# A change to a kernel

A Trainium2 kernel in raw Bass for eight cores. Each change is traced through the code before it is run; then its result is given, and at the end why.

## The inputs

From the reference program:

~~~python
kernel_name = 'mk_sandwich_d1_jaxref_2048_1ad3da'
def setup_inputs(seed: int = 0):
    np.random.seed(seed)
    _w = jnp.asarray
    def _L0_attn_setup():
        import jax, jax.numpy as jnp
        import numpy as np
        HIDDEN_DIM = 2048
        NUM_HEADS = 16
        HEAD_DIM = HIDDEN_DIM // NUM_HEADS
        key = jax.random.key(seed)
        ks = jax.random.split(key, 5)
        B, S, D = (1, 2048, HIDDEN_DIM)
        scale = 1.0 / np.sqrt(D)
        return {'x': jax.random.normal(ks[0], (B, S, D), dtype=jnp.float32), 'w_q': jax.random.normal(ks[1], (D, D), dtype=jnp.float32) * scale, 'w_k': jax.random.normal(ks[2], (D, D), dtype=jnp.float32) * scale, 'w_v': jax.random.normal(ks[3], (D, D), dtype=jnp.float32) * scale, 'w_o': jax.random.normal(ks[4], (D, D), dtype=jnp.float32) * scale}
    _L0_attn_in = _L0_attn_setup()
    def _L0_ffn_setup():
        import jax, jax.numpy as jnp
        import numpy as np
        DIM_IN = 2048
        DIM_HIDDEN = 8192
        key = jax.random.key(seed)
        k_x, k_g, k_u, k_d = jax.random.split(key, 4)
        s_in = 1.0 / np.sqrt(DIM_IN)
        s_hid = 1.0 / np.sqrt(DIM_HIDDEN)
        x = jax.random.normal(k_x, (4, 2048, DIM_IN), dtype=jnp.float32)
        w_gate = jax.random.uniform(k_g, (DIM_HIDDEN, DIM_IN), jnp.float32, -s_in, s_in)
        w_up = jax.random.uniform(k_u, (DIM_HIDDEN, DIM_IN), jnp.float32, -s_in, s_in)
        w_down = jax.random.uniform(k_d, (DIM_IN, DIM_HIDDEN), jnp.float32, -s_hid, s_hid)
        return {'x': x, 'w_gate': w_gate, 'w_up': w_up, 'w_down': w_down}
    _L0_ffn_in = _L0_ffn_setup()
    _d = {
        "L0_attn_x": _L0_attn_in["x"],
        "L0_attn_w_q": _L0_attn_in["w_q"],
        "L0_attn_w_k": _L0_attn_in["w_k"],
        "L0_attn_w_v": _L0_attn_in["w_v"],
        "L0_attn_w_o": _L0_attn_in["w_o"],
        "L0_ffn_w_gate": _L0_ffn_in["w_gate"],
        "L0_ffn_w_up": _L0_ffn_in["w_up"],
        "L0_ffn_w_down": _L0_ffn_in["w_down"],
    }
    _x0 = _d["L0_attn_x"]
    _d["L0_attn_x"] = jax.random.normal(jax.random.fold_in(jax.random.key(seed), 1), (4, 2048, 2048), dtype=_x0.dtype)
    del _x0
    return _d
~~~

## The kernel

This version passes the check below.

~~~python
import contextlib
import numpy as np
import concourse.bass as bass
import concourse.mybir as mybir
from concourse.bass_utils import run_bass_kernel_spmd
F32 = mybir.dt.float32
BF16 = mybir.dt.bfloat16
U8 = mybir.dt.uint8
AF = mybir.ActivationFunctionType
ALU = mybir.AluOpType
D = 2048
S = 2048
NQ = 1024
H = 16
NKC = 16
NTC = 16
NQC = 8
NHC = 64
EPS = 1e-5
QK = float(np.float32(1.0) / np.float32(np.sqrt(128.0)))
SH = 3.0
LN1T_O = 0
VT_O = 65536
OT_O = 131072
W_O = 163840
R_O = W_O + 12288
C_O = R_O + 34816
class Ctr:
    __slots__ = ("s", "n")
    def __init__(self, s):
        self.s = s
        self.n = 0
class Buf:
    __slots__ = ("h", "wid")
    def __init__(self, h, wid):
        self.h = h
        self.wid = wid
    def __call__(self, off, *dims):
        return bass.AP(self.h, off, [[self.wid, 128]] + [list(d) for d in dims])
    def r(self, off, n):
        return bass.AP(self.h, off, [[self.wid, 128], [1, n]])
def build_nc():
    nc = bass.Bass("TRN2", target_bir_lowering=False)
    xb = nc.dram_tensor("xb", [S, D], F32, kind="ExternalInput").ap()
    wq = nc.dram_tensor("wq", [H, 128, D], F32, kind="ExternalInput").ap()
    wk = nc.dram_tensor("wk", [H, 128, D], F32, kind="ExternalInput").ap()
    wv = nc.dram_tensor("wv", [4, 4, 128, D], F32, kind="ExternalInput").ap()
    wo = nc.dram_tensor("wo", [NKC, 128, D], F32, kind="ExternalInput").ap()
    wg = nc.dram_tensor("wg", [NHC, 128, D], F32, kind="ExternalInput").ap()
    wu = nc.dram_tensor("wu", [NHC, 128, D], F32, kind="ExternalInput").ap()
    wd = nc.dram_tensor("wd", [4, 16, 128, D], F32, kind="ExternalInput").ap()
    idn = nc.dram_tensor("idn", [128, 128], F32, kind="ExternalInput").ap()
    x2s = nc.dram_tensor("x2s", [NQ, D], F32).ap()
    out = nc.dram_tensor("out", [NQ, D], F32, kind="ExternalOutput").ap()
    es = contextlib.ExitStack()
    def at(name, off, wid, dt):
        with contextlib.ExitStack() as st:
            if off:
                st.enter_context(nc.sbuf_tensor("pad_" + name, [128, off], U8))
            h = st.enter_context(nc.sbuf_tensor(name, [128, wid], dt))
        return Buf(h, wid)
    PS = Buf(es.enter_context(nc.psum_tensor("ps", [128, 4096], F32)), 4096)
    LN1T = at("ln1t", LN1T_O, 32768, BF16)
    VT = at("vt", VT_O, 32768, BF16)
    OT = at("ot", OT_O, 16384, BF16)
    XS = at("xs", OT_O, 6144, F32)
    XN = at("xn", OT_O + 24576, 4096, BF16)
    W = at("w", W_O, 6144, BF16)
    WV = at("wvs", R_O, 16384, BF16)
    KT = at("kt", R_O, 4096, BF16)
    QT = at("qt", R_O + 8192, 2048, BF16)
    PT = at("pt", R_O + 12288, 5120, BF16)
    TA = at("ta", R_O + 22528, 1024, BF16)
    TB = at("tb", R_O + 24576, 1024, BF16)
    RB = at("rb", R_O + 26624, 1024, BF16)
    REC = at("rec", R_O + 28672, 512, F32)
    PVC = at("pvc", R_O + 30720, 1024, F32)
    TC0 = at("tc0", OT_O + 30720, 1024, BF16)
    IDENT = at("ident", C_O, 128, BF16)
    ONES = at("ones", C_O + 256, 128, BF16)
    ST = at("st", C_O + 512, 48, F32)
    MV = at("mv", C_O + 704, 8, F32)
    SDV = at("sdv", C_O + 736, 8, F32)
    FS = at("fs", C_O + 768, 192, F32)
    KON = at("kon", C_O + 1536, 2, F32)
    WO = [at("wo0", VT_O, 8192, BF16), at("wo1", VT_O + 16384, 8192, BF16),
          at("wo2", VT_O + 32768, 8192, BF16)]
    WOL = [at("wo12", W_O + 8192, 2048, BF16), at("wo13", W_O, 2048, BF16),
           at("wo14", LN1T_O + 12288, 2048, BF16), at("wo15", W_O + 4096, 2048, BF16)]
    XR = at("xr", LN1T_O + 16384, 6144, F32)
    XN3 = at("xn3", LN1T_O + 40960, 6144, BF16)
    TT = at("tt", LN1T_O + 53248, 2048, F32)
    LN3T = at("ln3t", R_O, 16384, BF16)
    WE = [at("we%d" % i, W_O + 4096 * i, 2048, BF16) for i in range(3)]
    WE += [at("we%d" % (3 + i), OT_O + 4096 * i, 2048, BF16) for i in range(3)]
    WX = [at("wx%d" % i, LN1T_O + 4096 * i, 2048, BF16) for i in range(3)]
    SIL = at("sil", OT_O + 12288, 2048, F32)
    RING = at("ring", OT_O, 16384, BF16)
    GA = at("ga", VT_O, 32768, BF16)
    GB = at("gb", LN1T_O, 32768, BF16)
    FO = at("fo", R_O, 12288, BF16)
    X2 = [at("x2_0", R_O + 24576, 2048, F32), at("x2_1", W_O, 2048, F32)]
    X2 += [at("x2_%d" % (2 + i), VT_O + 8192 * i, 2048, F32) for i in range(6)]
    def G(hc, off, n):
        return GA.r(1024 * hc + off, n) if hc < 32 else GB.r(1024 * (hc - 32) + off, n)
    def C(name):
        return Ctr(es.enter_context(nc.semaphore(name)))
    ops = {"t": [], "v": [], "s": [], "g": [], "y": []}
    past = {}
    def op(e, f, ctr=None, k=1):
        if ctr is None:
            ops[e].append(f)
            return None
        ctr.n += k
        ops[e].append(lambda eng, f=f, s=ctr.s, k=k: f(eng).then_inc(s, k))
        return ctr, ctr.n
    def wt(e, *toks):
        for tok in toks:
            if tok is None:
                continue
            c, v = tok
            if past.get((e, c), 0) >= v:
                continue
            past[(e, c)] = v
            ops[e].append(lambda eng, s=c.s, v=v: eng.wait_ge(s, v))
    def dma(e, dst, src, ctr):
        return op(e, lambda eng: eng.dma_start(dst, src), ctr, 16)
    def mm(dst, lhsT, rhs, start, stop, ctr=None):
        return op("t", lambda e: e.matmul(dst, lhsT, rhs, start=start, stop=stop), ctr)
    def act(dst, src, fn, ctr, bias=0.0, scale=1.0):
        return op("s", lambda e: e.activation(dst, src, fn, bias=bias, scale=scale), ctr)
    def copy_s(dst, src, ctr):
        return op("s", lambda e: e.activation(dst, src, AF.Copy), ctr)
    def tadd(dst, a, b, ctr):
        def f(e):
            with nc.allow_low_precision("bf16 softmax denominator tree"):
                return e.tensor_tensor(dst, a, b, ALU.add)
        return op("v", f, ctr)
    dI = C("dI")
    vK = C("vK")
    k_ident = dma("g", IDENT.r(0, 128), idn[:, :], dI)
    op("v", lambda e: e.memset(ONES.r(0, 128), 1.0))
    op("v", lambda e: e.memset(KON.r(0, 1), EPS))
    k_const = op("v", lambda e: e.memset(KON.r(1, 1), -SH), vK)
    wt("s", k_const)
    EPSC = KON.r(0, 1)
    NEGSH = KON.r(1, 1)
    dX = [C("dX%d" % i) for i in range(3)]
    dWV = [[C("dWV%d%d" % (i, c)) for c in range(4)] for i in range(2)]
    dW = [C("dW%d" % i) for i in range(3)]
    vB = C("vB")
    vM = C("vM")
    sSD = C("sSD")
    vRS = C("vRS")
    vXN = C("vXN")
    tT = C("tT")
    sT = C("sT")
    tV = C("tV")
    sV = C("sV")
    tG = C("tG")
    x_in, aggr, xnorm, xt_pe, lnt = {}, {}, {}, {}, {}
    bank_free = {b: None for b in range(8)}
    def x_load(tc):
        if tc >= 3:
            wt("y", xnorm[tc - 3])
        x_in[tc] = dma("y", XS.r((tc % 3) * 2048, 2048), xb[tc * 128:(tc + 1) * 128, :], dX[tc % 3])
    def row_aggr(p):
        wt("v", (vB, vB.n))
        return op("v", lambda e: e.bn_aggr(MV.r(p * 2, 2), ST.r(p * 24, 24)), vM)
    def row_rstd(p, tok):
        wt("s", tok)
        sd = act(SDV.r(p * 2, 1), MV.r(p * 2 + 1, 1), AF.Sqrt, sSD, bias=EPSC)
        wt("v", sd)
        rs = op("v", lambda e: e.reciprocal(SDV.r(p * 2 + 1, 1), SDV.r(p * 2, 1)), vRS)
        wt("v", rs)
        return rs
    def x_stats(tc):
        p, sl = tc % 2, tc % 3
        wt("v", x_in[tc], aggr.get(tc - 2))
        for c in range(4):
            op("v", lambda e, c=c: e.bn_stats(ST.r(p * 24 + c * 6, 6), XS.r(sl * 2048 + c * 512, 512)), vB)
        aggr[tc] = row_aggr(p)
    def x_norm(tc):
        p, sl = tc % 2, tc % 3
        row_rstd(p, aggr[tc])
        if tc >= 2:
            wt("v", xt_pe[tc - 2])
        xnorm[tc] = op("v", lambda e: e.tensor_scalar(
            XN.r(p * 2048, 2048), XS.r(sl * 2048, 2048), MV.r(p * 2, 1), SDV.r(p * 2 + 1, 1),
            ALU.subtract, ALU.mult), vXN)
    def x_transpose(tc):
        if tc == 0:
            wt("t", k_ident)
        wt("t", xnorm[tc])
        for q in range(4):
            wt("t", bank_free[q])
            for i in range(4):
                kc = 4 * q + i
                tok = mm(PS.r(q * 512 + i * 128, 128), XN.r((tc % 2) * 2048 + kc * 128, 128),
                         IDENT.r(0, 128), True, True, tT if i == 3 else None)
            wt("s", tok)
            bank_free[q] = copy_s(LN1T(4 * q * 2048 + tc * 128, (2048, 4), (1, 128)),
                                  PS(q * 512, (128, 4), (1, 128)), sT)
        xt_pe[tc] = tok
        lnt[tc] = bank_free[3]
    wv_in = {}
    def wv_load(g):
        for c in range(4):
            if g >= 2:
                wt("g", v_pe[(NTC - 1, g - 2)])
            wv_in[(g, c)] = dma("g", WV.r((g % 2) * 8192 + c * 2048, 2048), wv[g, c, :, :], dWV[g % 2][c])
    v_pe = {}
    v_sb = {}
    v_n = [0]
    def v_proj(tc, g):
        b = 4 + v_n[0] % 4
        v_n[0] += 1
        wt("t", lnt[tc], bank_free[b])
        for kc in range(NKC):
            if kc % 4 == 0:
                wt("t", wv_in[(g, kc // 4)])
            tok = mm(PS.r(b * 512, 512), LN1T.r(kc * 2048 + tc * 128, 128),
                     WV.r((g % 2) * 8192 + kc * 512, 512), kc == 0, kc == NKC - 1,
                     tV if kc == NKC - 1 else None)
        v_pe[(tc, g)] = tok
        wt("s", tok)
        bank_free[b] = v_sb[g] = copy_s(VT.r(g * 8192 + tc * 512, 512), PS.r(b * 512, 512), sV)
    w_in = {}
    w_done = {}
    def w_load(m):
        wt("g", w_done.get(m - 3))
        src = wq if m % 2 == 0 else wk
        w_in[m] = dma("g", W.r((m % 3) * 2048, 2048), src[m // 2, :, :], dW[m % 3])
    for tc in range(3):
        x_load(tc)
    wv_load(0)
    wv_load(1)
    for m in range(3):
        w_load(m)
    x_stats(0)
    x_stats(1)
    x_norm(0)
    x_transpose(0)
    x_load(3)
    x_stats(2)
    x_norm(1)
    for k in range(NTC):
        if k + 4 < NTC:
            x_load(k + 4)
        if k + 3 < NTC:
            x_stats(k + 3)
        if k + 2 < NTC:
            x_norm_later = k + 2
        else:
            x_norm_later = None
        if k == 0:
            x_transpose(1)
        if x_norm_later is not None:
            x_norm(x_norm_later)
        v_proj(k, 0)
        if k + 2 < NTC:
            x_transpose(k + 2)
        if k >= 4:
            v_proj(k - 4, 1)
    wv_load(2)
    for tc in range(12, NTC):
        v_proj(tc, 1)
    wv_load(3)
    for g in (2, 3):
        for tc in range(NTC):
            v_proj(tc, g)
    sG = C("sG")
    tS = C("tS")
    sE = C("sE")
    tPV = C("tPV")
    sPV = C("sPV")
    vT = C("vT")
    vR = C("vR")
    tD = C("tD")
    vRec = C("vRec")
    vO = C("vO")
    tO = C("tO")
    dWO = [C("dWO%d" % i) for i in range(7)]
    k_sb, q_sb = {}, {}
    rot = [0]
    def next_bank():
        rot[0] += 1
        return 6 + (rot[0] - 1) % 2
    def proj_group(h, gi):
        b = next_bank()
        m = 2 * h if gi < 2 else 2 * h + 1
        t0 = 512 * gi if gi < 2 else 512 * (gi - 2)
        for kc in range(NKC):
            if kc == 0:
                wt("t", bank_free[b], w_in[m])
            last = kc == NKC - 1
            tok = mm(PS.r(b * 512, 512), W.r((m % 3) * 2048 + kc * 128, 128),
                     LN1T.r(kc * 2048 + t0, 512), kc == 0, last, tG if last else None)
            if last:
                w_done[m] = tok
                wt("s", tok)
                if gi < 2:
                    dst = QT.r((h % 2) * 1024 + t0, 512)
                else:
                    dst = KT.r((h % 2) * 2048 + t0, 512)
                bank_free[b] = copy_s(dst, PS.r(b * 512, 512), sG)
                if gi < 2:
                    q_sb[(h, gi)] = bank_free[b]
                else:
                    k_sb[(h, gi - 2)] = bank_free[b]
            yield
    exp_tok, pv_tok, tree_tok, sum_tok, pvc_tok, o_tok = {}, {}, {}, {}, {}, {}
    def scores(h, i):
        pr = i % 2
        if i == 0:
            wt("t", q_sb[(h, 0)], q_sb[(h, 1)])
            wt("t", bank_free[0], bank_free[1])
        if i == 1:
            wt("t", bank_free[2], bank_free[3])
        if i % 4 == 0:
            wt("t", k_sb[(h, i // 4)])
        n = 16 * h + i
        if n >= 2:
            wt("t", exp_tok[n - 2])
        for hf in range(2):
            tok = mm(PS.r(pr * 1024 + hf * 512, 512), KT.r((h % 2) * 2048 + i * 128, 128),
                     QT.r((h % 2) * 1024 + hf * 512, 512), True, True, tS if hf else None)
        wt("s", tok)
        if n >= 5:
            wt("s", pv_tok[n - 5], tree_tok[(n - 5) // 2])
        exp_tok[n] = act(PT.r((n % 5) * 1024, 1024), PS.r(pr * 1024, 1024), AF.Exp, sE,
                         bias=NEGSH, scale=QK)
        bank_free[2 * pr] = bank_free[2 * pr + 1] = exp_tok[n]
    def pv(h, i):
        n = 16 * h + i
        if i == 0:
            wt("t", v_sb[h // 4], bank_free[4], bank_free[5])
        wt("t", exp_tok[n])
        for hf in range(2):
            tok = mm(PS.r((4 + hf) * 512, 512), VT.r((h // 4) * 8192 + i * 512 + (h % 4) * 128, 128),
                     PT.r((n % 5) * 1024 + hf * 512, 512), i == 0, i == 15, tPV if hf else None)
        pv_tok[n] = tok
        if i == 15:
            wt("s", tok)
            if h >= 1:
                wt("s", o_tok[(h - 1, 1)])
            pvc_tok[h] = copy_s(PVC.r(0, 1024), PS.r(2048, 1024), sPV)
            bank_free[4] = bank_free[5] = pvc_tok[h]
    def tree(h, i):
        n = 16 * h + i
        r = i // 4
        dst = TA if i % 4 == 1 else TB
        wt("v", exp_tok[n], (vT, vT.n), (vR, vR.n))
        tree_tok[n // 2] = tadd(dst.r(0, 1024), PT.r(((n - 1) % 5) * 1024, 1024),
                                PT.r((n % 5) * 1024, 1024), vT)
        if i % 4 != 3:
            return
        wt("v", tree_tok[n // 2])
        part = tadd((TC0 if r == 0 else TA).r(0, 1024), TA.r(0, 1024), TB.r(0, 1024), vT)
        if r == 0:
            return
        wt("v", part)
        if r == 1 and h >= 1:
            wt("v", den_tok[(h - 1, 1)])
        sum_tok[h] = tadd(RB.r(0, 1024), (TC0 if r == 1 else RB).r(0, 1024), TA.r(0, 1024), vR)
    den_tok = {}
    def denominators(h, hf, b):
        wt("t", sum_tok[h], bank_free[b])
        den_tok[(h, hf)] = tok = mm(PS.r(b * 512, 512), ONES.r(0, 128), RB.r(hf * 512, 512), True, True, tD)
        wt("v", tok, (vO, vO.n))
        bank_free[b] = rec = op("v", lambda e: e.reciprocal(REC.r(0, 512), PS.r(b * 512, 512)), vRec)
        wt("v", rec, pvc_tok[h])
        o_tok[(h, hf)] = op("v", lambda e: e.tensor_tensor(
            OT.r(h * 1024 + hf * 512, 512), PVC.r(hf * 512, 512), REC.r(0, 512), ALU.mult), vO)
    wo_in = {}
    def wo_load(c, tok):
        wt("g", tok)
        wo_in[c] = dma("g", WO[c](0, (2048, 4), (1, 2048)),
                       bass.AP(wo.tensor, c * 4 * 128 * D, [[D, 128], [128 * D, 4], [1, D]]), dWO[c])
    def wo_last(kc, tok):
        wt("g", tok)
        wo_in[kc] = dma("g", WOL[kc - 12].r(0, 2048), wo[kc, :, :], dWO[kc - 9])
    def wo_at(kc, j):
        return WO[kc // 4].r((kc % 4) * 2048 + j * 512, 512) if kc < 12 else WOL[kc - 12].r(j * 512, 512)
    o_pe = {}
    def o_bank(n):
        if n in (6, 7):
            return n - 6
        return [6, 7, 2, 3, 4, 5][(n if n < 6 else n - 8) % 6]
    def oproj(n, kc):
        qc, j = n // 4, n % 4
        b = o_bank(n)
        if kc == 0:
            wt("t", bank_free[b])
        wt("t", wo_in[kc // 4 if kc < 12 else kc], o_tok[(kc, 0 if qc < 4 else 1)])
        tok = mm(PS.r(b * 512, 512), OT.r(kc * 1024 + qc * 128, 128),
                 wo_at(kc, j), kc == 0, kc == NKC - 1,
                 tO if kc == NKC - 1 else None)
        if kc == NKC - 1:
            o_pe[n] = tok
    for gi in range(4):
        for _ in proj_group(0, gi):
            pass
    w_load(3)
    def fill_of(h):
        for hh, gi in ((h, 4), (h, 5), (h + 1, 0), (h + 1, 1), (h + 1, 2), (h + 1, 3)):
            if hh == H:
                break
            yield from proj_group(hh, gi)
            if gi == 5 and h + 2 < H:
                w_load(2 * h + 4)
            if gi == 1 and h + 2 < H:
                w_load(2 * h + 5)
            if gi == 5 and h == H - 2:
                wo_last(12, w_done[2 * h + 1])
            if gi == 1 and h == H - 2:
                wo_last(13, w_done[2 * h + 2])
            if gi == 5 and h == H - 1:
                wo_last(14, w_done[2 * h + 1])
                wo_last(15, w_done[2 * h + 1])
        if h == H - 1:
            for n in (0, 1):
                for kc in range(14):
                    oproj(n, kc)
                    yield
    FILL = [6, 6, 6, 6, 6, 6, 6, 6, 6, 6, 6, 6, 6, 6, 6, 6]
    LASTFILL = [4, 4, 4, 4, 4, 4, 4, 4, 3, 4, 3, 4, 3, 4, 3, 4]
    for h in range(H):
        fills = FILL if h < H - 1 else LASTFILL
        fill = fill_of(h)
        for i in range(16):
            scores(h, i)
            if h >= 1 and i in (3, 6):
                denominators(h - 1, 0 if i == 3 else 1, next_bank())
            for _ in range(fills[i]):
                next(fill, None)
            if i >= 2:
                pv(h, i - 2)
            elif h >= 1:
                pv(h - 1, 14 + i)
            if i % 2:
                tree(h, i)
            if i == 1 and h in (4, 8, 12):
                wo_load(h // 4 - 1, pv_tok[16 * h - 1])
        next(fill, None)
    oproj(0, 14)
    pv(H - 1, 14)
    oproj(1, 14)
    pv(H - 1, 15)
    for n in (2, 3):
        for kc in range(15):
            oproj(n, kc)
        denominators(H - 1, n - 2, n - 2)
    for kc in range(15):
        oproj(4, kc)
    dXR = [C("dXR%d" % i) for i in range(3)]
    dXS = [C("dXS%d" % i) for i in range(3)]
    vP = C("vP")
    sTT = C("sTT")
    vAd = C("vAd")
    vN3 = C("vN3")
    tT3 = C("tT3")
    sT3 = C("sT3")
    dWE = [C("dWE%d" % i) for i in range(9)]
    xr_in, x2_st, n3_tok, t3_pe, add_tok = {}, {}, {}, {}, {}
    ln3 = {}
    def xr_load(qc):
        sl = qc % 3
        if qc >= 3:
            wt("y", x2_st[qc - 3], n3_tok[qc - 3])
        else:
            wt("y", w_done[2 * H - 1])
        xr_in[qc] = dma("y", XR.r(sl * 2048, 2048), xb[qc * 128:(qc + 1) * 128, :], dXR[sl])
    def o_stats(n):
        b = o_bank(n)
        wt("v", o_pe[n])
        op("v", lambda e: e.bn_stats(ST.r((n % 4) * 6, 6), PS.r(b * 512, 512)), vB)
    def o_chain(qc):
        sl, p = qc % 3, qc % 2
        rs = row_rstd(0, row_aggr(0))
        nm = op("v", lambda e: e.tensor_scalar(MV.r(4, 1), MV.r(0, 1), SDV.r(1, 1), -1.0, ALU.mult, ALU.mult), vP)
        wt("s", nm)
        tt = []
        for j in range(4):
            n = 4 * qc + j
            wt("s", add_tok.get((qc - 1, j)))
            b = o_bank(n)
            tt.append(act(TT.r(j * 512, 512), PS.r(b * 512, 512), AF.Identity, sTT,
                          bias=MV.r(4, 1), scale=SDV.r(1, 1)))
            bank_free[b] = tt[-1]
        wt("v", xr_in[qc])
        def add(j):
            wt("v", tt[j])
            o = sl * 2048 + j * 512
            add_tok[(qc, j)] = op("v", lambda e: e.tensor_tensor(
                XR.r(o, 512), XR.r(o, 512), TT.r(j * 512, 512), ALU.add), vAd)
        def stats(j):
            wt("v", add_tok[(qc, j)])
            op("v", lambda e: e.bn_stats(ST.r(24 + j * 6, 6), XR.r(sl * 2048 + j * 512, 512)), vB)
        add(0)
        add(1)
        stats(0)
        add(2)
        stats(1)
        add(3)
        stats(2)
        stats(3)
        wt("y", add_tok[(qc, 3)])
        x2_st[qc] = dma("y", x2s[qc * 128:(qc + 1) * 128, :], XR.r(sl * 2048, 2048), dXS[sl])
    def o_norm(qc):
        sl = qc % 3
        row_rstd(1, row_aggr(1))
        if qc >= 3:
            wt("v", t3_pe[qc - 3])
        n3_tok[qc] = op("v", lambda e: e.tensor_scalar(
            XN3.r(sl * 2048, 2048), XR.r(sl * 2048, 2048), MV.r(2, 1), SDV.r(3, 1),
            ALU.subtract, ALU.mult), vN3)
        if qc + 3 < NQC:
            xr_load(qc + 3)
    def t3(qc, q):
        b = q % 2
        wt("t", n3_tok[qc], bank_free[b])
        for i in range(4):
            kc = 4 * q + i
            tok = mm(PS.r(b * 512 + i * 128, 128), XN3.r((qc % 3) * 2048 + kc * 128, 128),
                     IDENT.r(0, 128), True, True, tT3 if i == 3 else None)
        t3_pe[qc] = tok
        wt("s", tok)
        bank_free[b] = copy_s(LN3T(4 * q * 1024 + qc * 128, (1024, 4), (1, 128)),
                              PS(b * 512, (128, 4), (1, 128)), sT3)
        ln3[qc] = bank_free[b]
    we_in, we_done = {}, {}
    def we_buf(m):
        return WX[m] if m < 3 else WE[m % 6]
    def we_load(m, tok=None):
        wt("g", tok, we_done.get(m - 6) if m >= 9 else None)
        src = wg if m % 2 == 0 else wu
        we_in[m] = dma("g", we_buf(m).r(0, 2048), src[m // 2, :, :], dWE[m if m < 3 else 3 + m % 6])
    for qc in range(3):
        xr_load(qc)
    for m in range(3):
        we_load(m, w_done[2 * H - 1])
    for n in range(5):
        oproj(n, 15)
        o_stats(n)
        if n == 3:
            o_chain(0)
    t3_at = [(qc, q) for qc in range(NQC) for q in range(4)]
    for n in range(5, 4 * NQC):
        qc, j = n // 4, n % 4
        if n >= 10:
            t3(*t3_at.pop(0))
        for kc in range(NKC):
            oproj(n, kc)
        o_stats(n)
        if j == 1:
            o_norm(qc - 1)
        if j == 3:
            o_chain(qc)
    o_norm(NQC - 1)
    for m in range(3, 9):
        we_load(m, o_pe[4 * NQC - 1])
    tE = C("tE")
    sS = C("sS")
    vG = C("vG")
    e_n = [0]
    sil_free = {}
    e_pe = [None]
    def eproj(hc, kind, hf, banks):
        m = 2 * hc + kind
        b = banks[e_n[0] % len(banks)]
        e_n[0] += 1
        wt("t", we_in[m], bank_free[b], ln3[4 * hf + 3])
        for kc in range(NKC):
            last = kc == NKC - 1
            tok = mm(PS.r(b * 512, 512), we_buf(m).r(kc * 128, 128),
                     LN3T.r(kc * 1024 + hf * 512, 512), kc == 0, last, tE if last else None)
        we_done[m] = e_pe[0] = tok
        return b, tok
    def gated(hc, hf, gb, ub):
        sl = (2 * hc + hf) % 4
        wt("s", gb[1], sil_free.get(sl))
        bank_free[gb[0]] = sil = act(SIL.r(sl * 512, 512), PS.r(gb[0] * 512, 512), AF.Silu, sS)
        wt("v", ub[1], sil)
        bank_free[ub[0]] = sil_free[sl] = op("v", lambda e: e.tensor_tensor(
            G(hc, hf * 512, 512), SIL.r(sl * 512, 512), PS.r(ub[0] * 512, 512), ALU.mult), vG)
        return sil_free[sl]
    B6 = [2, 3, 4, 5, 6, 7]
    B8 = [0, 1, 2, 3, 4, 5, 6, 7]
    for hf in range(2):
        for hc in range(3):
            if hf == 0 and hc:
                t3(*t3_at.pop(0))
            gb = eproj(hc, 0, hf, B6)
            if hf == 0:
                t3(*t3_at.pop(0))
            ub = eproj(hc, 1, hf, B6)
            if hf == 0:
                t3(*t3_at.pop(0))
            gated(hc, hf, gb, ub)
        if hf == 0:
            while t3_at:
                t3(*t3_at.pop(0))
    for m in range(9, 12):
        we_load(m)
    e_n[0] = 0
    for hc in range(3, NHC):
        if hc == 32:
            for qc in range(NQC):
                wt("v", x2_st[qc])
        gbs = [eproj(hc, 0, hf, B8) for hf in range(2)]
        ubs = [eproj(hc, 1, hf, B8) for hf in range(2)]
        for hf in range(2):
            g_tok = gated(hc, hf, gbs[hf], ubs[hf])
        for m in (2 * hc + 6, 2 * hc + 7):
            if m < 2 * NHC:
                we_load(m)
    dRG = [C("dRG%d" % i) for i in range(8)]
    dX2s = [C("dY%d" % i) for i in range(NQC)]
    dO = [C("dO%d" % i) for i in range(NQC)]
    tF = C("tF")
    tFq = C("tFq")
    sF = C("sF")
    vF = C("vF")
    sX = C("sX")
    vY = C("vY")
    SLOT = [5, 6, 7, 0, 1, 2, 3, 4]
    ring_in, ring_done = {}, {}
    def ring_load(n):
        if n < 3:
            wt("g", o_pe[4 * NQC - 1])
        elif n < 8:
            wt("g", e_pe[0], g_tok)
        else:
            wt("g", ring_done[n - 8])
        ring_in[n] = dma("g", RING.r(SLOT[n % 8] * 2048, 2048), wd[n // 16, n % 16, :, :], dRG[n % 8])
    def x2_load(qc, tok):
        wt("y", tok, x2_st[qc])
        return dma("y", X2[qc].r(0, 2048), x2s[qc * 128:(qc + 1) * 128, :], dX2s[qc])
    for n in range(8):
        ring_load(n)
    x2_in = {0: x2_load(0, e_pe[0]), 1: x2_load(1, e_pe[0])}
    def fmm(j, n, i, qc, ctr=None):
        hc = 4 * (n % 16) + i
        return mm(PS.r(qc * 512, 512), G(hc, qc * 128, 128), RING.r(SLOT[n % 8] * 2048 + i * 512, 512),
                  hc == 0, hc == NHC - 1, ctr)
    for j in range(4):
        X = 2 if j < 3 else 6
        for q in range(16 - X):
            n = 16 * j + q
            wt("t", ring_in[n])
            for i in range(4):
                for qc in range(NQC):
                    if q == 0 and i == 0:
                        wt("t", bank_free[qc])
                        if j == 0 and qc == 0:
                            wt("t", g_tok)
                    tok = fmm(j, n, i, qc, tFq if (i == 3 and qc == NQC - 1) else None)
            ring_done[n] = tok
            if n + 8 < 64:
                ring_load(n + 8)
            if j == 3 and q in (3, 5):
                for qc in ((2, 3, 4, 5) if q == 3 else (6, 7)):
                    x2_in[qc] = x2_load(qc, tok)
        for q in range(16 - X, 16):
            wt("t", ring_in[16 * j + q])
        for qc in range(NQC):
            for q in range(16 - X, 16):
                n = 16 * j + q
                for i in range(4):
                    end = q == 15 and i == 3
                    tok = fmm(j, n, i, qc, tF if end else (tFq if qc == NQC - 1 and i == 3 else None))
                if qc == NQC - 1:
                    ring_done[n] = tok
            done = tok
            wt("v", done)
            st = op("v", lambda e, qc=qc, j=j: e.bn_stats(FS.r(qc * 24 + j * 6, 6), PS.r(qc * 512, 512)), vB)
            if j < 3:
                wt("s", st)
                bank_free[qc] = copy_s(FO.r(qc * 1536 + j * 512, 512), PS.r(qc * 512, 512), sF)
                continue
            p = qc % 2
            wt("v", st)
            ag = op("v", lambda e, qc=qc, p=p: e.bn_aggr(MV.r(p * 2, 2), FS.r(qc * 24, 24)), vM)
            row_rstd(p, ag)
            nm = op("v", lambda e, p=p: e.tensor_scalar(
                MV.r(4 + p, 1), MV.r(p * 2, 1), SDV.r(p * 2 + 1, 1), -1.0, ALU.mult, ALU.mult), vP)
            wt("s", nm, x2_in[qc])
            halves = [(1536, 512), (0, 768), (768, 768)]
            xs = [act(X2[qc].r(o, w), X2[qc].r(o, w), AF.Identity, sX, bias=MV.r(4 + p, 1)) for o, w in halves]
            wt("v", (sF, sF.n))
            for (o, w), t in zip(halves, xs):
                wt("v", t)
                src = PS.r(qc * 512, 512) if o == 1536 else FO.r(qc * 1536 + o, w)
                y_tok = op("v", lambda e, o=o, w=w, src=src, p=p, qc=qc: e.scalar_tensor_tensor(
                    X2[qc].r(o, w), src, SDV.r(p * 2 + 1, 1), X2[qc].r(o, w), ALU.mult, ALU.add), vY)
            wt("y", y_tok)
            dma("y", out[qc * 128:(qc + 1) * 128, :], X2[qc].r(0, 2048), dO[qc])
        if j < 3:
            for n in (16 * j + 14, 16 * j + 15):
                ring_load(n + 8)
    for qc in range(NQC):
        wt("y", (dO[qc], 16))
    with nc.Block() as block:
        @block.tensor
        def _(eng):
            for f in ops["t"]:
                f(eng)
        @block.vector
        def _(eng):
            for f in ops["v"]:
                f(eng)
        @block.scalar
        def _(eng):
            for f in ops["s"]:
                f(eng)
        @block.gpsimd
        def _(eng):
            for f in ops["g"]:
                f(eng)
        @block.sync
        def _(eng):
            for f in ops["y"]:
                f(eng)
    es.close()
    return nc
_NC_CACHE = [None]
def _layouts(w_q, w_k, w_v, w_o, w_gate, w_up, w_down):
    def rows(wm, n):
        return np.ascontiguousarray(wm.reshape(n, 128, NKC, 128).transpose(0, 3, 2, 1)).reshape(n, 128, D)
    wv_t = np.ascontiguousarray(
        w_v.reshape(4, 512, 4, 4, 128).transpose(0, 2, 4, 3, 1)).reshape(4, 4, 128, D)
    wo_t = np.ascontiguousarray(w_o.reshape(D, NKC, 128).transpose(1, 2, 0))
    wd_t = np.ascontiguousarray(
        w_down.reshape(4, 512, 16, 4, 128).transpose(0, 2, 4, 3, 1)).reshape(4, 16, 128, D)
    return rows(w_q, H), rows(w_k, H), wv_t, wo_t, rows(w_gate, NHC), rows(w_up, NHC), wd_t
def kernel(L0_attn_x, L0_attn_w_q, L0_attn_w_k, L0_attn_w_v, L0_attn_w_o,
           L0_ffn_w_gate, L0_ffn_w_up, L0_ffn_w_down):
    x = np.asarray(L0_attn_x, dtype=np.float32)
    wq_t, wk_t, wv_t, wo_t, wg_t, wu_t, wd_t = _layouts(
        np.asarray(L0_attn_w_q, np.float32), np.asarray(L0_attn_w_k, np.float32),
        np.asarray(L0_attn_w_v, np.float32), np.asarray(L0_attn_w_o, np.float32),
        np.asarray(L0_ffn_w_gate, np.float32), np.asarray(L0_ffn_w_up, np.float32),
        np.asarray(L0_ffn_w_down, np.float32))
    if _NC_CACHE[0] is None:
        _NC_CACHE[0] = build_nc()
    nc = _NC_CACHE[0]
    shared = {"wq": wq_t, "wk": wk_t, "wv": wv_t, "wo": wo_t, "wg": wg_t, "wu": wu_t, "wd": wd_t,
              "idn": np.eye(128, dtype=np.float32)}
    in_maps = []
    for core in range(8):
        b, half = core // 2, core % 2
        own = x[b, half * NQ:(half + 1) * NQ, :]
        oth = x[b, (1 - half) * NQ:(2 - half) * NQ, :]
        m = dict(shared)
        m["xb"] = np.ascontiguousarray(np.concatenate([own, oth], axis=0))
        in_maps.append(m)
    res = run_bass_kernel_spmd(nc, in_maps, core_ids=list(range(8)))
    full = np.empty((4, S, D), np.float32)
    for core in range(8):
        b, half = core // 2, core % 2
        full[b, half * NQ:(half + 1) * NQ, :] = res.results[core]["out"]
    return full
~~~

## The check

Each version is built for the chip and then run in the instruction-level simulator with its race detector on. The run must end, and the outputs must be finite and agree with the reference within bounds. A version can fail by a data race, a semaphore race, a deadlock, NaN or inf, wrong values, a read of memory that it has not written, or a refusal by the build. The simulator fills memory that was never written with NaN and refuses most reads of bytes that still belong to an earlier tile. The race detector takes semaphore waits and drains, with what follows from them, as order. Queue order serves between TensorE's matmuls and transposes, except in the row-tile case below; on another engine it does not order a compute instruction's write after an earlier compute instruction's read, whatever the distance. It also counts as data races, when nothing orders them, two engines on one PSUM bank and 32-partition quadrant, reads included; two matmuls from different row tiles of one tiling mode into one bank and quadrant; and two Pool instructions in which different Q7 cores both read or both write the same 16 partitions, the cores being counted from each operand's start partition. A wait on an engine's compute instruction covers its earlier compute instructions. Most reads of SBUF or PSUM bytes last written under another tensor's name are refused, padding included.

## Change 1, to the kernel above

~~~diff
--- before.py
+++ after.py
@@ -63,7 +63,8 @@
     LN1T = at("ln1t", LN1T_O, 32768, BF16)
     VT = at("vt", VT_O, 32768, BF16)
     OT = at("ot", OT_O, 16384, BF16)
-    XS = at("xs", OT_O, 6144, F32)
+    XS = [at("xs%d" % i, o, 2048, F32) for i, o in enumerate(
+        (OT_O, OT_O + 8192, OT_O + 16384, VT_O + 49152, VT_O + 57344))]
     XN = at("xn", OT_O + 24576, 4096, BF16)
     W = at("w", W_O, 6144, BF16)
     WV = at("wvs", R_O, 16384, BF16)
@@ -145,7 +146,7 @@
     wt("s", k_const)
     EPSC = KON.r(0, 1)
     NEGSH = KON.r(1, 1)
-    dX = [C("dX%d" % i) for i in range(3)]
+    dX = [C("dX%d" % i) for i in range(5)]
     dWV = [[C("dWV%d%d" % (i, c)) for c in range(4)] for i in range(2)]
     dW = [C("dW%d" % i) for i in range(3)]
     vB = C("vB")
@@ -161,9 +162,9 @@
     x_in, aggr, xnorm, xt_pe, lnt = {}, {}, {}, {}, {}
     bank_free = {b: None for b in range(8)}
     def x_load(tc):
-        if tc >= 3:
-            wt("y", xnorm[tc - 3])
-        x_in[tc] = dma("y", XS.r((tc % 3) * 2048, 2048), xb[tc * 128:(tc + 1) * 128, :], dX[tc % 3])
+        if tc >= 5:
+            wt("y", xnorm[tc - 5])
+        x_in[tc] = dma("y", XS[tc % 5].r(0, 2048), xb[tc * 128:(tc + 1) * 128, :], dX[tc % 5])
     def row_aggr(p):
         wt("v", (vB, vB.n))
         return op("v", lambda e: e.bn_aggr(MV.r(p * 2, 2), ST.r(p * 24, 24)), vM)
@@ -175,18 +176,18 @@
         wt("v", rs)
         return rs
     def x_stats(tc):
-        p, sl = tc % 2, tc % 3
+        p, xs = tc % 2, XS[tc % 5]
         wt("v", x_in[tc], aggr.get(tc - 2))
         for c in range(4):
-            op("v", lambda e, c=c: e.bn_stats(ST.r(p * 24 + c * 6, 6), XS.r(sl * 2048 + c * 512, 512)), vB)
+            op("v", lambda e, c=c: e.bn_stats(ST.r(p * 24 + c * 6, 6), xs.r(c * 512, 512)), vB)
         aggr[tc] = row_aggr(p)
     def x_norm(tc):
-        p, sl = tc % 2, tc % 3
+        p, xs = tc % 2, XS[tc % 5]
         row_rstd(p, aggr[tc])
         if tc >= 2:
             wt("v", xt_pe[tc - 2])
         xnorm[tc] = op("v", lambda e: e.tensor_scalar(
-            XN.r(p * 2048, 2048), XS.r(sl * 2048, 2048), MV.r(p * 2, 1), SDV.r(p * 2 + 1, 1),
+            XN.r(p * 2048, 2048), xs.r(0, 2048), MV.r(p * 2, 1), SDV.r(p * 2 + 1, 1),
             ALU.subtract, ALU.mult), vXN)
     def x_transpose(tc):
         if tc == 0:
@@ -204,69 +205,79 @@
         xt_pe[tc] = tok
         lnt[tc] = bank_free[3]
     wv_in = {}
-    def wv_load(g):
+    def wv_load(g, after=(None, None, None, None)):
         for c in range(4):
             if g >= 2:
                 wt("g", v_pe[(NTC - 1, g - 2)])
+            wt("g", after[c])
             wv_in[(g, c)] = dma("g", WV.r((g % 2) * 8192 + c * 2048, 2048), wv[g, c, :, :], dWV[g % 2][c])
     v_pe = {}
     v_sb = {}
-    v_n = [0]
-    def v_proj(tc, g):
-        b = 4 + v_n[0] % 4
-        v_n[0] += 1
-        wt("t", lnt[tc], bank_free[b])
-        for kc in range(NKC):
-            if kc % 4 == 0:
-                wt("t", wv_in[(g, kc // 4)])
+    v_bank = {}
+    def v_part(tc, g, c):
+        if c == 0:
+            v_bank[(tc, g)] = 4 + len(v_bank) % 4
+            wt("t", lnt[tc], bank_free[v_bank[(tc, g)]])
+        b = v_bank[(tc, g)]
+        wt("t", wv_in[(g, c)])
+        for kc in range(4 * c, 4 * c + 4):
             tok = mm(PS.r(b * 512, 512), LN1T.r(kc * 2048 + tc * 128, 128),
                      WV.r((g % 2) * 8192 + kc * 512, 512), kc == 0, kc == NKC - 1,
                      tV if kc == NKC - 1 else None)
-        v_pe[(tc, g)] = tok
-        wt("s", tok)
+        if c == 3:
+            v_pe[(tc, g)] = tok
+    def v_out(tc, g):
+        b = v_bank[(tc, g)]
+        wt("s", v_pe[(tc, g)])
         bank_free[b] = v_sb[g] = copy_s(VT.r(g * 8192 + tc * 512, 512), PS.r(b * 512, 512), sV)
+    def v_proj(tc, g):
+        for c in range(4):
+            v_part(tc, g, c)
+        v_out(tc, g)
     w_in = {}
     w_done = {}
     def w_load(m):
         wt("g", w_done.get(m - 3))
         src = wq if m % 2 == 0 else wk
         w_in[m] = dma("g", W.r((m % 3) * 2048, 2048), src[m // 2, :, :], dW[m % 3])
-    for tc in range(3):
+    def x_norm_behind(tc):
+        if tc < NTC:
+            x_stats(tc)
+        x_norm(tc - 1)
+        if tc + 4 < NTC:
+            x_load(tc + 4)
+    for tc in range(5):
         x_load(tc)
     wv_load(0)
-    wv_load(1)
+    x_stats(0)
+    for tc in range(4):
+        x_norm_behind(tc + 1)
+        x_transpose(tc)
+        if tc:
+            for t in range(tc):
+                v_part(t, 0, tc - 1)
+            for c in range(tc):
+                v_part(tc, 0, c)
+    for tc in (4, 5):
+        x_norm_behind(tc + 1)
+        x_transpose(tc)
+        for t in (2 * tc - 8, 2 * tc - 7):
+            v_part(t, 0, 3)
+            v_out(t, 0)
+    x_norm_behind(7)
+    for k in range(4, NTC):
+        if k + 2 < NTC:
+            x_transpose(k + 2)
+        v_proj(k, 0)
+        if k + 4 <= NTC:
+            x_norm_behind(k + 4)
+    wv_load(1, [x_in[tc] for tc in (7, 9, 11, 13)])
+    wt("g", x_in[NTC - 1])
     for m in range(3):
         w_load(m)
-    x_stats(0)
-    x_stats(1)
-    x_norm(0)
-    x_transpose(0)
-    x_load(3)
-    x_stats(2)
-    x_norm(1)
-    for k in range(NTC):
-        if k + 4 < NTC:
-            x_load(k + 4)
-        if k + 3 < NTC:
-            x_stats(k + 3)
-        if k + 2 < NTC:
-            x_norm_later = k + 2
-        else:
-            x_norm_later = None
-        if k == 0:
-            x_transpose(1)
-        if x_norm_later is not None:
-            x_norm(x_norm_later)
-        v_proj(k, 0)
-        if k + 2 < NTC:
-            x_transpose(k + 2)
-        if k >= 4:
-            v_proj(k - 4, 1)
-    wv_load(2)
-    for tc in range(12, NTC):
-        v_proj(tc, 1)
-    wv_load(3)
-    for g in (2, 3):
+    for g in (1, 2, 3):
+        if g >= 2:
+            wv_load(g)
         for tc in range(NTC):
             v_proj(tc, g)
     sG = C("sG")
@@ -423,8 +434,8 @@
                 for kc in range(14):
                     oproj(n, kc)
                     yield
-    FILL = [6, 6, 6, 6, 6, 6, 6, 6, 6, 6, 6, 6, 6, 6, 6, 6]
-    LASTFILL = [4, 4, 4, 4, 4, 4, 4, 4, 3, 4, 3, 4, 3, 4, 3, 4]
+    FILL = [6, 5, 5, 6, 5, 5, 8, 8, 6, 5, 5, 6, 5, 5, 8, 8]
+    LASTFILL = [6, 5, 5, 6, 5, 5, 3, 3, 3, 3, 3, 3, 3, 3, 2, 2]
     for h in range(H):
         fills = FILL if h < H - 1 else LASTFILL
         fill = fill_of(h)
@@ -480,14 +491,14 @@
         rs = row_rstd(0, row_aggr(0))
         nm = op("v", lambda e: e.tensor_scalar(MV.r(4, 1), MV.r(0, 1), SDV.r(1, 1), -1.0, ALU.mult, ALU.mult), vP)
         wt("s", nm)
-        tt = []
-        for j in range(4):
+        tt = {}
+        for j in ((2, 3, 0, 1) if qc == 1 else range(4)):
             n = 4 * qc + j
             wt("s", add_tok.get((qc - 1, j)))
             b = o_bank(n)
-            tt.append(act(TT.r(j * 512, 512), PS.r(b * 512, 512), AF.Identity, sTT,
-                          bias=MV.r(4, 1), scale=SDV.r(1, 1)))
-            bank_free[b] = tt[-1]
+            tt[j] = act(TT.r(j * 512, 512), PS.r(b * 512, 512), AF.Identity, sTT,
+                          bias=MV.r(4, 1), scale=SDV.r(1, 1))
+            bank_free[b] = tt[j]
         wt("v", xr_in[qc])
         def add(j):
             wt("v", tt[j])
@@ -585,26 +596,23 @@
         bank_free[ub[0]] = sil_free[sl] = op("v", lambda e: e.tensor_tensor(
             G(hc, hf * 512, 512), SIL.r(sl * 512, 512), PS.r(ub[0] * 512, 512), ALU.mult), vG)
         return sil_free[sl]
-    B6 = [2, 3, 4, 5, 6, 7]
+    B6 = [6, 7, 2, 3, 4, 5]
     B8 = [0, 1, 2, 3, 4, 5, 6, 7]
     for hf in range(2):
-        for hc in range(3):
+        for hc in range(4):
             if hf == 0 and hc:
                 t3(*t3_at.pop(0))
             gb = eproj(hc, 0, hf, B6)
-            if hf == 0:
+            if hf == 0 and t3_at:
                 t3(*t3_at.pop(0))
             ub = eproj(hc, 1, hf, B6)
-            if hf == 0:
+            if hf == 0 and t3_at and hc < 3:
                 t3(*t3_at.pop(0))
             gated(hc, hf, gb, ub)
-        if hf == 0:
-            while t3_at:
-                t3(*t3_at.pop(0))
-    for m in range(9, 12):
+    for m in range(9, 14):
         we_load(m)
     e_n[0] = 0
-    for hc in range(3, NHC):
+    for hc in range(4, NHC):
         if hc == 32:
             for qc in range(NQC):
                 wt("v", x2_st[qc])
@@ -644,24 +652,27 @@
         hc = 4 * (n % 16) + i
         return mm(PS.r(qc * 512, 512), G(hc, qc * 128, 128), RING.r(SLOT[n % 8] * 2048 + i * 512, 512),
                   hc == 0, hc == NHC - 1, ctr)
+    late = [b for pair in (gbs, ubs) for b, _ in pair]
+    early = [b for b in range(8) if b not in late] + late
     for j in range(4):
-        X = 2 if j < 3 else 6
+        X = 2 if j < 3 else 7
         for q in range(16 - X):
             n = 16 * j + q
             wt("t", ring_in[n])
             for i in range(4):
-                for qc in range(NQC):
+                for qc in (early if j == q == i == 0 else range(NQC)):
                     if q == 0 and i == 0:
                         wt("t", bank_free[qc])
-                        if j == 0 and qc == 0:
-                            wt("t", g_tok)
                     tok = fmm(j, n, i, qc, tFq if (i == 3 and qc == NQC - 1) else None)
             ring_done[n] = tok
             if n + 8 < 64:
                 ring_load(n + 8)
-            if j == 3 and q in (3, 5):
-                for qc in ((2, 3, 4, 5) if q == 3 else (6, 7)):
-                    x2_in[qc] = x2_load(qc, tok)
+            if j == 3 and q == 8:
+                wt("y", ring_in[63])
+                for qc in range(2, NQC):
+                    x2_in[qc] = x2_load(qc, ring_done[16 * j + 5])
+        if j == 0:
+            wt("t", g_tok)
         for q in range(16 - X, 16):
             wt("t", ring_in[16 * j + q])
         for qc in range(NQC):
@@ -686,21 +697,25 @@
             nm = op("v", lambda e, p=p: e.tensor_scalar(
                 MV.r(4 + p, 1), MV.r(p * 2, 1), SDV.r(p * 2 + 1, 1), -1.0, ALU.mult, ALU.mult), vP)
             wt("s", nm, x2_in[qc])
-            halves = [(1536, 512), (0, 768), (768, 768)]
-            xs = [act(X2[qc].r(o, w), X2[qc].r(o, w), AF.Identity, sX, bias=MV.r(4 + p, 1)) for o, w in halves]
-            wt("v", (sF, sF.n))
-            for (o, w), t in zip(halves, xs):
-                wt("v", t)
-                src = PS.r(qc * 512, 512) if o == 1536 else FO.r(qc * 1536 + o, w)
-                y_tok = op("v", lambda e, o=o, w=w, src=src, p=p, qc=qc: e.scalar_tensor_tensor(
+            hi = act(X2[qc].r(1024, 1024), X2[qc].r(1024, 1024), AF.Identity, sX, bias=MV.r(4 + p, 1))
+            wt("v", (sF, sF.n), x2_in[qc])
+            def scaled(o, w, src, p=p, qc=qc):
+                return op("v", lambda e: e.scalar_tensor_tensor(
                     X2[qc].r(o, w), src, SDV.r(p * 2 + 1, 1), X2[qc].r(o, w), ALU.mult, ALU.add), vY)
-            wt("y", y_tok)
-            dma("y", out[qc * 128:(qc + 1) * 128, :], X2[qc].r(0, 2048), dO[qc])
+            lo = scaled(0, 1024, FO.r(qc * 1536, 1024))
+            wt("s", lo)
+            lo = act(X2[qc].r(0, 1024), X2[qc].r(0, 1024), AF.Identity, sX, bias=MV.r(4 + p, 1))
+            wt("v", hi)
+            scaled(1024, 512, FO.r(qc * 1536 + 1024, 512))
+            hi = scaled(1536, 512, PS.r(qc * 512, 512))
+            for o, tok in ((0, lo), (1024, hi)):
+                wt("y", tok)
+                dma("y", out[qc * 128:(qc + 1) * 128, o:o + 1024], X2[qc].r(o, 1024), dO[qc])
         if j < 3:
             for n in (16 * j + 14, 16 * j + 15):
                 ring_load(n + 8)
     for qc in range(NQC):
-        wt("y", (dO[qc], 16))
+        wt("y", (dO[qc], 32))
     with nc.Block() as block:
         @block.tensor
         def _(eng):
~~~

### Trace

1. Hunks, in order.
 - `XS` becomes five F32 buffers: OT_O+0/8192/16384 and VT_O+49152/57344.
 - `dX` grows to five semaphores. `x_load`, `x_stats` and `x_norm` index by tc%5.
 - `wv_load` gains `after`. `v_proj` splits into `v_part`/`v_out` with `v_bank` (banks 4-7). The layer-norm/V prologue is reordered.
 - `FILL`/`LASTFILL` are new. `o_chain(1)` runs j in order 2,3,0,1.
 - `B6` is rotated, the first FFN phase takes hc 0..3, preloads are m 9..13, and the main loop starts at hc 4.
 - Down projection: `early` bank order, `g_tok` wait moved to the tail, X=7 at j=3, X2 loads at q==8.
 - Epilogue: half-row pipeline, two output DMAs, final wait 32.

2. XS slots. Loads 0..4 go first; `x_norm_behind(tc)` then loads tc+4, and `wt("y", xnorm[tc - 5])` makes load 5 wait for norm 0. The last is tc=11, which loads 15. `x_stats(5)` runs at tc=5, and load 5 was issued at tc=1. Norm tc follows stats tc on Vector, so the xnorm wait covers both readers. Could VT writes hit XS[3] or XS[4]? These bytes are VT group 3 exactly (3*8192*2=49152). Its first `v_out` waits for tV of a matmul behind `wt("t", xnorm[15])`. Closed, and pv reads only bytes rewritten as `vt`.

3. Statistics slots. Order is stats 0, stats 1, norm 0, stats 2, norm 1, and so on. Does `bn_aggr` 2 overwrite MV slot 0 while norm 0 reads it? `wt("v", (vB, vB.n))` waits for bn_stats that were issued after norm 0, and a wait on an engine's compute instruction covers its earlier compute instructions. ScalarE's Sqrt 2 waits for aggr 2, which is past reciprocal 0. Reciprocal 2 waits for that Sqrt, so norm 0's read of SDV is past too. ST slot reuse is closed by `aggr.get(tc - 2)`.

4. Transpose tokens. Norm 2 needs xt_pe[0], traced before `x_norm_behind(3)`. Norm 6 needs xt_pe[4], traced before `x_norm_behind(7)`. At k=4: transpose 6, V 4, stats 8, norm 7 (xt_pe[5] exists). At k=12: transpose 14, then `x_norm_behind(16)` skips stats and runs norm 15. At k=13: transpose 15. All 16 appear once.

5. V parts. The right side is evaluated before insertion, so `len(v_bank)` gives banks 4,5,6,7 to (0..3, 0). tc=1: part 0 of rows 0 and 1. tc=2: part 1 of rows 0,1 and parts 0,1 of row 2. tc=3: part 2 of rows 0..2 and parts 0..2 of row 3. tc=4 and 5 finish rows 0,1 and then 2,3. Each part runs once, in order.
 Do the four open groups spoil one another's bits? The Trainium skill's PSUM page confines a first matmul's clearing to its own bank and quadrants; the groups have separate banks, and transposes use banks 0-3. Row 4 takes bank 4 behind `bank_free[4]`, set by `v_out(0, 0)`. Group 0's last copy is row 15, so `v_sb[0]` covers the group.

6. Weight queue. `wv_load(1)` writes WV's unused second half after x_in 7, 9, 11 and 13. For example x_in[7] is dX[2] at 32. Could load 12 help reach 32? It is issued only after xnorm[7], which follows a wait for 32, so no. W buffers 0..2 are fresh, loaded before `proj_group`. `wv_load(2)` waits for v_pe[(15, 0)], and `wv_load(3)` for v_pe[(15, 1)].

7. Fills. FILL sums to 2*(6+5+5+6+5+5+8+8)=96, six groups of 16. K groups 2 and 3 are complete after 32 calls, by i=5, ahead of their use at i=8 and 12. Denominators come at 16 and 32 calls, between groups; `next_bank` alternates and `wt("t", ..., bank_free[b])` guards reuse.
 LASTFILL is 32+24+4=60, which equals 32 projection steps plus 28 `oproj` steps. `oproj(0, 0)` now begins at i=6, after `denominators(14, 1)`; its kc==0 wait takes whichever release bank 6 has. `o_tok` for kc up to 13 and `wo_in` 12 and 13 exist. `wo_last(14)` and `(15)` still wait for w_done[31].

8. `o_chain(1)`. n=6,7 map to banks 0,1, now released first. `add(0)` waits for tt[0], third in the queue, and add(2)'s wait is dropped only because a higher sTT value was already met. TT reuse waits for add 2 and 3 of row block 0, which cover add 0 and 1. `add(1)` covers the last ScalarE read of MV 4 before the next nm. It closes.

9. First FFN phase. Ten t3 calls remain: 2+3+3+2 with `hc < 3` false at hc=3, so all ten are issued before hf=1 needs ln3[7]. m=7 uses WE[1], loaded in `range(3, 9)`. Loads 9..13 wait for we_done[3..7], the prior occupants of their slots. hc=4 then loads 14 and 15, so none is missed or repeated. SIL slots remain guarded by `sil_free`.

10. Moved `g_tok`. The main loop runs 59 full-width trips before hc=63, so hc=63 starts at 236%8=4, banks 4,5,6,7. Thus late=[4,5,6,7] and early=[0..7]. Does PE read G before Vector wrote it? j=0's body reads hc 0..55. The up projections of hc=63 waited for bank_free[6] and [7], the vG tokens of hc=61, which cover those. hc 56..63 are in the tail, behind `wt("t", g_tok)`. Each bank is still awaited at q=i=0: banks 4,5 by Silu, 6,7 by the multiply. Closed.

11. Ring and X2. With X=7 the body is n=48..56 and the tail n=57..63. Ring 63 is requested after n=55, before the tail, and seven held slots fit in eight. X2[2..7] occupy VT_O to VT_O+49152, GA hc 0..23. j=3 reads these in q=0..5, and `ring_done[16 * j + 5]` is q=5's last matmul. Later reads start at hc 24. `wt("y", ring_in[63])` waits for a DMA already issued, so no cycle arises.

12. Epilogue values. High half: X2 gets the bias first, then rstd times FO[1024:1536] and PS. Low half: FO[0:1024]*rstd+X2 first, bias afterwards. Both equal the intended sum. Widths 1024+512+512 make 2048, and each Vector op has at most one PSUM tensor.
 Vector now reads X2 directly, and `wt("v", (sF, sF.n), x2_in[qc])` covers that. The second act waits for `lo`; Vector waits for `hi` before touching the upper half.

13. Removed wait in the epilogue. Vector no longer waits for the low-half act, which reads MV 4+p. Can nm of qc+2 overwrite it? Before that nm, Vector waits for Sqrt of qc+1 and qc+2, both queued on ScalarE behind that act, so completion covers it. SDV's rstd is rewritten after a Sqrt that waited for a later bn_aggr, past the `scaled` reads. The upper output DMA waits for the last vY, the lower for sX. Two DMAs share dO, but only the full 32 is awaited, which needs every increment of both.

14. Deadlock: every token is created before it is awaited in trace order, and the literal 32 equals two increments of 16, so no cycle is possible. Semaphores stay near one hundred.

15. Every suspicion closes. The riskiest access is the down projection's early read of G without `g_tok`, closed by the bank_free waits of hc=63's up projections; next is MV 4+p, closed by the Sqrt waits in `row_rstd`. The forecast is a pass.

Verdict before the run: it passes the check (chance of passing: 92 in 100).

### Result

The version passed the check. It also gave the right result on a Trainium2 chip.

## Why change 1 passed

A near version read memory that it had not written, or went out of bounds:

~~~text
RuntimeError: Attempt to read data for sbuf tensor ln3t (id: 80) accessed memory that's potentially conflicting with
  - tb (line 60, 
~~~

From that version to this one:

~~~diff
--- before.py
+++ after.py
@@ -607,5 +607,5 @@
                 t3(*t3_at.pop(0))
             ub = eproj(hc, 1, hf, B6)
-            if hf == 0 and t3_at and hc in (1, 2):
+            if hf == 0 and t3_at and hc < 3:
                 t3(*t3_at.pop(0))
             gated(hc, hf, gb, ub)
~~~

The change replaces the loop `while t3_at: t3(*t3_at.pop(0))`, which emptied the list whatever its length, with hand-placed pops. The list starts with 32 entries and `n >= 10` pops one for each n from 10 to 31, so ten remain. With `hc < 3` the pops are 2 at hc=0, 3 at hc=1, 3 at hc=2 and 2 at hc=3: ten.

With `hc in (1, 2)` hc=0 gives one and the sum is nine. The entry (7, 3) is never run, so rows kc 12 to 15 of `LN3T` keep columns 896 to 1023 unwritten. The wait on `ln3[4 * hf + 3]` does not notice, because (7, 0) to (7, 2) already set `ln3[7]`. Row 12 starts 12*1024*2 = 24576 bytes into `R_O`, exactly where `TB` lies, and is 2048 bytes long like `TB`. The first such read, by the hf=1 projections, is the likely one behind the message about `ln3t` and `tb`. The deciding rule, from the check and the message, is that most reads of bytes last written under another tensor's name are refused; the count comes from the code.

The trace in hindsight. The forecast was right. Step 9 decided it: it counts "Ten t3 calls remain: 2+3+3+2" and places all ten before hf=1 reads `ln3[7]`, which is the count that the near version misses by one. Step 15 ranks the early read of G as riskiest, while the near run shows the pop count to be a tight place too. The pass on the simulator and the chip's right result agree with the closures of steps 2, 5, 10, 11 and 13. No step rested on left-out lines.

To carry over. When a loop that drains a work list is replaced by hand-placed pops, count the remaining entries against every guarded pop. Check also whether a token keyed by block is set by its earlier parts, since the wait then passes while the last part is missing.
